# A change to a kernel

A Trainium2 kernel in Tile for eight cores. Each change is traced through the code before it is run; then its result is given, and at the end why.

## The inputs

From the reference program:

~~~python
kernel_name = 'mk_prb_d1_jaxref_r8_c470a9'
~~~

The reference program's inputs, by name, type and shape, before any split over the cores:

~~~text
L0_attn_x: bfloat16 [16, 512, 128]
L0_attn_Wq: bfloat16 [128, 1024]
L0_attn_Wk: bfloat16 [128, 1024]
L0_attn_Wv: bfloat16 [128, 1024]
L0_attn_Wo: bfloat16 [1024, 128]
L0_attn_bo: bfloat16 [128]
L0_attn_rel_pos_bias: bfloat16 [16, 128]
L0_ffn_wqkv: bfloat16 [2, 128, 1536]
L0_ffn_q_scale: bfloat16 [2, 64]
L0_ffn_k_scale: bfloat16 [2, 64]
L0_ffn_wo: bfloat16 [2, 512, 128]
L0_ffn_ln_g: bfloat16 [2, 128]
L0_ffn_ln_b: bfloat16 [2, 128]
L0_ffn_w1: bfloat16 [2, 128, 682]
L0_ffn_b1: bfloat16 [2, 682]
L0_ffn_w2: bfloat16 [2, 341, 128]
L0_ffn_b2: bfloat16 [2, 128]
~~~

## The kernel

This version passes the check below.

~~~python
import numpy as np
import ml_dtypes
from concourse import mybir
import concourse.bass as bass
from concourse.libnrt import PhysicalAddress, get_dma_mask_from_physical, logical_to_physical_core_id
A = mybir.AluOpType
AF = mybir.ActivationFunctionType
BF = mybir.dt.bfloat16
F32 = mybir.dt.float32
NEG = -30000.0
def input_shard_spec():
    return {"L0_attn_x": (("core_a", "core_b", "hbm"), None, None)}
def _consts():
    c = {}
    c["ident"] = np.eye(128)
    c["center"] = np.eye(128) - 1.0 / 128
    c["mean"] = np.full((128, 128), 1.0 / 128)
    r = np.arange(128)[:, None] - 64
    q = np.arange(64)[None, :]
    ok = (r <= q) & (q <= r + 64)
    m = np.where(ok, 0.0, NEG)
    m0 = np.where(ok & (r >= 0), 0.0, NEG)
    c["mask"] = np.concatenate([m0] + [m] * 7, axis=1)
    sel = np.zeros((128, 4, 128))
    for j in range(4):
        for p in range(128):
            for o in range(128):
                if o // 8 == j * 4 + p // 32:
                    sel[p, j, o] = 1.0
    c["sel"] = sel.reshape(128, 512)
    n, dh = 512, 64
    half_idx = np.arange(0, dh, 2, dtype=np.float32)
    inv_freq = (1.0 / 10000.0 ** (half_idx / dh)).astype(np.float32)
    t = np.arange(n, dtype=np.float32)
    fr = t[:, None] * inv_freq[None, :]
    base = (half_idx + 0.4 * dh) / (1.4 * dh)
    power = (t - n // 2) / 32.0
    sc = base[None, :] ** power[:, None]
    cos, sin = np.cos(fr), np.sin(fr)
    for nm, a in (("cq", cos * sc), ("sq", sin * sc), ("ck", cos / sc), ("sk", sin / sc)):
        c[nm] = np.tile(a.T, (4, 1))
    offs, parts, o = {}, [], 0
    for k, v in c.items():
        offs[k] = (o, v.shape[1])
        parts.append(v)
        o += v.shape[1]
    return offs, np.concatenate(parts, axis=1).astype(ml_dtypes.bfloat16)
def kernel(tc, ins, outs):
    nc = tc.nc
    out = outs[0]
    x = ins["L0_attn_x"]
    offs, cnp = _consts()
    cdram = nc.inline_tensor(cnp, name="kconst")
    NC = cnp.shape[1]
    SMALL = offs["cq"][0]
    from contextlib import ExitStack
    with ExitStack() as es:
        cp = es.enter_context(tc.sbuf_pool(name="const", bufs=1))
        wp = es.enter_context(tc.sbuf_pool(name="work", bufs=2))
        pS = es.enter_context(tc.psum_pool(name="psS", bufs=2))
        pF = es.enter_context(tc.psum_pool(name="psF", bufs=2))
        def stile(shape=(128, 2, 512), dt=F32):
            return pS.tile([*shape], dt, name="s", tag="s")
        def ftile(shape=(128, 2, 512), dt=F32):
            return pF.tile([*shape], dt, name="f", tag="f")
        def nosync(frm, to):
            tc.add_manual_dep(frm, to.name, mybir.DependencyInfo(mybir.DependencyClass.NoSync, mybir.DependencyReason.DATA), reason="table order")
        def act(*a, **k):
            i = nc.scalar.activation(*a, **k)
            ins = getattr(i, "ins", i)
            return ins
        pes = ExitStack()
        pp = pes.enter_context(tc.sbuf_pool(name="pro", bufs=1))
        nc.scalar.preload_act_table_set("natural_log_exp_and_others")
        xt = pp.tile([128, 8, 128], BF, name="xt")
        nc.sync.dma_start(out=xt[:].rearrange("p (b m) c -> p b m c", b=2), in_=x[:, :, :].rearrange("b (p m) c -> p b m c", m=4))
        cs = cp.tile([128, SMALL], BF, name="cs")
        ct = pp.tile([128, NC - SMALL], BF, name="ct")
        nc.scalar.dma_start(out=cs[:, :SMALL], in_=cdram[:, :SMALL])
        def C(k):
            o, n = offs[k]
            return cs[:, o:o + n] if o < SMALL else ct[:, o - SMALL:o - SMALL + n]
        wraw = []
        wvf = []
        for l in range(2):
            wraw.append(pp.tile([128, 1024], BF, name=f"wraw{l}"))
            wvf.append(cp.tile([128, 512], BF, name=f"wvf{l}"))
        wq = cp.tile([128, 1024], BF, name="wq")
        wk = cp.tile([128, 1024], BF, name="wk")
        wv = cp.tile([128, 1024], BF, name="wv")
        nc.sync.dma_start(out=wraw[0][:], in_=ins["L0_ffn_wqkv"][0, :, 0:1024])
        nc.scalar.dma_start(out=wv[:], in_=ins["L0_attn_Wv"][:, :])
        nc.sync.dma_start(out=wvf[0][:], in_=ins["L0_ffn_wqkv"][0, :, 1024:1536])
        nc.scalar.dma_start(out=wq[:], in_=ins["L0_attn_Wq"][:, :])
        nc.sync.dma_start(out=wk[:], in_=ins["L0_attn_Wk"][:, :])
        nc.sync.dma_start(out=ct[:], in_=cdram[:, SMALL:])
        rows = pp.tile([32, 128], BF, name="rows")
        nc.vector.memset(rows[:], 0.0)
        relb = cp.tile([16, 128], BF, name="relb")
        for ti, nm in enumerate(("L0_ffn_q_scale", "L0_ffn_k_scale")):
            src = ins[nm][:, :].rearrange("l (f d) -> (l f) d", f=2).unsqueeze(1).to_broadcast([4, 4, 32])
            nc.sync.dma_start(out=rows[ti * 4:ti * 4 + 4, :].rearrange("r (h d) -> r h d", h=4), in_=src)
        nc.sync.dma_start(out=rows[8:10, :], in_=ins["L0_ffn_ln_g"][:, :])
        nc.sync.dma_start(out=rows[10:12, :], in_=ins["L0_ffn_ln_b"][:, :])
        nc.sync.dma_start(out=rows[12:14, :], in_=ins["L0_ffn_b2"][:, :])
        b1v = ins["L0_ffn_b1"][:, :].rearrange("l (a j) -> (l a) j", a=2)
        for k, n in enumerate((128, 128, 85)):
            nc.sync.dma_start(out=rows[14 + k * 4:18 + k * 4, 0:n], in_=b1v[:, k * 128:k * 128 + n])
        nc.sync.dma_start(out=relb[:], in_=ins["L0_attn_rel_pos_bias"][:, :])
        nc.sync.dma_start(out=wraw[1][:], in_=ins["L0_ffn_wqkv"][1, :, 0:1024])
        nc.sync.dma_start(out=wvf[1][:], in_=ins["L0_ffn_wqkv"][1, :, 1024:1536])
        w1a = pp.tile([128, 2, 682], BF, name="w1a")
        nc.sync.dma_start(out=w1a[:], in_=ins["L0_ffn_w1"][:, :, :].rearrange("l p c -> p l c"))
        w1s = [w1a[:, 0], w1a[:, 1]]
        wo2, w2s = [], []
        for l in range(2):
            t = cp.tile([128, 4, 128], BF, name=f"wo2{l}")
            nc.sync.dma_start(out=t[:], in_=ins["L0_ffn_wo"][l, :, :].rearrange("(k p) c -> p k c", p=128))
            wo2.append(t)
            t = cp.tile([128, 3, 128], BF, name=f"w2{l}")
            nc.sync.dma_start(out=t[:, 0:2, :], in_=ins["L0_ffn_w2"][l, 0:256, :].rearrange("(k p) c -> p k c", p=128))
            nc.sync.dma_start(out=t[:85, 2, :], in_=ins["L0_ffn_w2"][l, 256:341, :])
            w2s.append(t)
        wo = cp.tile([128, 8, 128], BF, name="wo")
        nc.sync.dma_start(out=wo[:], in_=ins["L0_attn_Wo"][:, :].rearrange("(k p) c -> p k c", p=128))
        bob = cp.tile([128, 2, 128], BF, name="bob")
        nc.sync.dma_start(out=bob[:, 0, :], in_=ins["L0_attn_bo"][:].partition_broadcast(128))
        nc.sync.dma_start(out=bob[:, 1, :], in_=ins["L0_ffn_b2"][1, :].partition_broadcast(128))
        gath = [nc.dram_tensor(f"gath{b}", [8, 128, 512], BF) for b in range(2)]
        zt = cp.tile([128, 64], BF, name="zt")
        nc.gpsimd.memset(zt[:], 0.0)
        def zero_gath(b, after):
            i = nc.sync.dma_start(out=gath[b][:, :, :].flatten().rearrange("(q k f) -> q k f", q=128, f=64), in_=zt[:].unsqueeze(1).to_broadcast([128, 64, 64]))
            nosync(getattr(i, "ins", i), getattr(after, "ins", after))
        ident = C("ident")
        eps5 = cp.tile([128, 1], F32, name="eps5")
        nc.vector.memset(eps5[:], 1e-5)
        eps30 = cp.tile([128, 1], F32, name="eps30")
        nc.vector.memset(eps30[:], 1e-30)
        st = cp.tile([128, 8, 6], F32, name="st")
        mv = cp.tile([128, 8, 2], F32, name="mv")
        for t in range(8):
            nc.vector.bn_stats(out=st[:, t, :], in_=xt[:, t, :])
        for t in range(8):
            nc.vector.bn_aggr(out=mv[:, t, :], in_=st[:, t, :])
        lv = cp.tile([128, 8], F32, name="lv")
        rs = cp.tile([128, 8], F32, name="rs")
        act(lv[:], mv[:, :, 1], AF.Ln, bias=eps5[:, 0:1])
        act(rs[:], lv[:], AF.Exp, scale=-0.5)
        xn = pp.tile([128, 8, 128], BF, name="xn")
        for t in range(8):
            nc.vector.tensor_scalar(out=xn[:, t, :], in0=xt[:, t, :], scalar1=mv[:, t, 0:1], scalar2=rs[:, t:t + 1],
                                    op0=A.subtract, op1=A.mult)
        xnT = cp.tile([128, 1024], BF, name="xnT")
        hT0 = cp.tile([128, 2, 512], BF, name="hT")
        hT = [hT0, hT0]
        nc.gpsimd.memset(hT0[64:128, :, 0:1], 0.0)
        xnp = ftile([128, 1024], BF)
        for t in range(8):
            nc.tensor.transpose(xnp[:, t * 128:(t + 1) * 128], xn[:, t, :], ident)
        nc.vector.tensor_copy(xnT[:].rearrange("c (b p m) -> c b p m", b=2, m=4), xnp[:].rearrange("c (b m p) -> c b p m", b=2, m=4))
        def shift_into(dst, src, b, eng):
            eng.tensor_copy(dst[0:64, b, :], src[0:64, b * 512:(b + 1) * 512])
            eng.tensor_copy(dst[64:128, b, 1:512], src[64:128, b * 512:b * 512 + 511])
        shift_into(hT[0], xnT, 0, nc.vector)
        shift_into(hT[0], xnT, 1, nc.vector)
        cvp = stile([128, 32], BF)
        nc.tensor.transpose(cvp[:], rows[:], ident[0:32, 0:32])
        cv = cp.tile([128, 32], F32, name="cv")
        nc.vector.tensor_copy(cv[:], cvp[:])
        ncv = cp.tile([128, 8], F32, name="ncv")
        nc.vector.tensor_scalar(out=ncv[:], in0=cv[:, 0:8], scalar1=-1.0, scalar2=None, op0=A.mult)
        lnbb = cp.tile([128, 2], BF, name="lnbb")
        nc.vector.tensor_copy(lnbb[:], cv[:, 10:12])
        lngf = cv[:, 8:10]
        b2f = cv[:, 12:14]
        wqk = []
        tabs = []
        w1p = []
        b1p = []
        for l in range(2):
            t = cp.tile([128, 2, 2, 2, 128], BF, name=f"wqk{l}")
            for ty in range(2):
                for g in range(2):
                    nc.gpsimd.tensor_copy(
                        t[:, ty, g].rearrange("p f (h d) -> p f h d", h=4),
                        wraw[l][:, ty * 512 + g * 256:ty * 512 + g * 256 + 256].rearrange("p (h f d) -> p f h d", h=4, f=2))
            wqk.append(t)
            tt = cp.tile([128, 2, 2, 2, 512], BF, name=f"tab{l}")
            for ty, (cn, sn) in enumerate((("cq", "sq"), ("ck", "sk"))):
                nc.vector.tensor_scalar(out=tt[:, ty, 0, 0, :], in0=C(cn), scalar1=cv[:, ty * 4 + l * 2:ty * 4 + l * 2 + 1], scalar2=None, op0=A.mult)
                nc.vector.tensor_scalar(out=tt[:, ty, 0, 1, :], in0=C(cn), scalar1=cv[:, ty * 4 + l * 2 + 1:ty * 4 + l * 2 + 2], scalar2=None, op0=A.mult)
                nc.vector.tensor_scalar(out=tt[:, ty, 1, 0, :], in0=C(sn), scalar1=ncv[:, ty * 4 + l * 2 + 1:ty * 4 + l * 2 + 2], scalar2=None, op0=A.mult)
                nc.vector.tensor_scalar(out=tt[:, ty, 1, 1, :], in0=C(sn), scalar1=cv[:, ty * 4 + l * 2:ty * 4 + l * 2 + 1], scalar2=None, op0=A.mult)
            tabs.append(tt)
        HB = [(0, 128), (128, 128), (256, 85)]
        for l in range(2):
            bp = stile([128, 6])
            nc.vector.memset(bp[:], 0.0)
            for ag in range(2):
                for k, (o, n) in enumerate(HB):
                    nc.tensor.matmul(bp[:n, ag * 3 + k:ag * 3 + k + 1], w1s[l][:, ag * 341 + o:ag * 341 + o + n],
                                     lnbb[:, l:l + 1], start=True, stop=True)
            bb = cp.tile([128, 6], F32, name=f"b1p{l}")
            nc.vector.tensor_tensor(out=bb[:].rearrange("p (a k) -> p a k", a=2), in0=bp[:].rearrange("p (a k) -> p a k", a=2), in1=cv[:, 14:26].rearrange("p (k l a) -> p l a k", k=3, l=2)[:, l], op=A.add)
            b1p.append(bb)
            t = cp.tile([128, 682], BF, name=f"w1p{l}")
            nc.vector.tensor_scalar(out=t[:], in0=w1s[l], scalar1=lngf[:, l:l + 1], scalar2=None, op0=A.mult)
            w1p.append(t)
        xb = cp.tile([128, 8, 128], F32, name="xb")
        nc.gpsimd.tensor_tensor(out=bob[:, 0, :], in0=bob[:, 0, :], in1=bob[:, 1, :], op=A.add)
        nc.gpsimd.tensor_tensor(out=xb[:], in0=xt[:], in1=bob[:, 0:1, :].to_broadcast([128, 8, 128]), op=A.add)
        nb0 = cp.tile([16, 1], F32, name="nb0")
        nc.vector.tensor_scalar(out=nb0[:], in0=relb[:, 0:1], scalar1=-1.0 / 64, scalar2=None, op0=A.mult)
        erow = cp.tile([16, 384], BF, name="erow")
        nc.vector.memset(erow[:, 0:128], 1.0)
        nc.vector.memset(erow[:, 256:384], 0.0)
        act(erow[:, 128:256], relb[:], AF.Exp, scale=1.0 / 64, bias=nb0[:, 0:1])
        escr = nc.dram_tensor("escr", [16, 384], BF)
        nc.sync.dma_start(out=escr[:, :], in_=erow[:])
        EB = cp.tile([128, 16, 256], BF, name="EB")
        hank = bass.AP(tensor=escr, offset=0, ap=[[1, 128], [384, 16], [1, 256]])
        nc.sync.dma_start(out=EB[:], in_=hank)
        KP = [cp.tile([128, 2, 2, 576], BF, name=f"KP{b}") for b in range(2)]
        QP = [cp.tile([128, 2, 2, 512], BF, name=f"QP{b}") for b in range(2)]
        VO = [cp.tile([128, 4, 8, 65], BF, name=f"VO{b}") for b in range(2)]
        VE = [cp.tile([128, 4, 8, 65], BF, name=f"VE{b}") for b in range(2)]
        VA = cp.tile([128, 8, 16, 65], BF, name="VA")
        for b in range(2):
            nc.gpsimd.memset(KP[b][:, :, :, 0:64], 0.0)
            nc.gpsimd.memset(VO[b][:, :, :, 64:65], 1.0)
            nc.gpsimd.memset(VE[b][0:64, 0, :, :], 0.0)
        nc.gpsimd.memset(VA[:, :, :, 64:65], 1.0)
        pes.close()
        cp2 = es.enter_context(tc.sbuf_pool(name="const2", bufs=1, reuse_waits="tile"))
        x1 = cp2.tile([128, 1024], BF, name="x1T")
        x1T = [x1, x1]
        x2T = [cp2.tile([128, 1024], BF, name="x2T")]
        gT2 = cp.tile([128, 3, 2, 512], BF, name="gT")
        OT0 = cp2.tile([128, 8, 512], BF, name="OTA")
        OTA = [OT0, OT0]
        def normalize(o, dst, tag):
            rc = wp.tile([128, 2, 4, 1], F32, name=tag, bufs=3)
            nc.vector.reciprocal(rc[:], o[:, :, :, 64:65])
            nc.vector.tensor_tensor(out=dst.rearrange("p m (h d) -> p h m d", h=2), in0=o[:, :, :, 0:64],
                                    in1=rc[:].to_broadcast([128, 2, 4, 64]), op=A.mult)
        def oview(t):
            return t[:, :, 0:260].rearrange("p h (m d) -> p h m d", m=4)
        rnd = {}
        def ffn_qkv(l, b):
            h = hT0[:, b, :]
            XS = {}
            SQS = {}
            for ty in range(2):
                for g in range(2):
                    X = wp.tile([128, 2, 512], BF, name="X", bufs=5)
                    SQ = wp.tile([128, 2, 512], BF, name="SQ", bufs=3)
                    XS[ty, g] = X
                    SQS[ty, g] = SQ
                    p = ftile()
                    for f in range(2):
                        nc.tensor.matmul(p[:, f, :], wqk[l][:, ty, g, f, :], h, start=True, stop=True)
                    act(X[:], p[:], AF.Copy)
                    nc.vector.tensor_tensor(out=SQ[:], in0=X[:], in1=X[:], op=A.mult)
                    yield
            for mm in range(2):
                p = ftile()
                for m in range(2):
                    nc.tensor.matmul(p[:, m, :], h[:, (mm * 2 + m) * 128:(mm * 2 + m + 1) * 128], wvf[l][:], start=True, stop=True)
                act(VO[b][:, mm * 2:mm * 2 + 2, :, 0:64], p[:].rearrange("p m (h d) -> p m h d", h=8), AF.Copy)
                yield
            pn = ftile()[:, 0, :]
            i = 0
            for ty in range(2):
                for g in range(2):
                    for f in range(2):
                        nc.tensor.matmul(pn, C("sel")[:, (ty * 2 + g) * 128:(ty * 2 + g + 1) * 128], SQS[ty, g][:, f, :],
                                         start=(i == 0), stop=(i == 7))
                        i += 1
            nc.sync.dma_start(out=VE[b][64:128, :], in_=VO[b][0:64, :])
            nc.sync.dma_start(out=VE[b][0:64, 1:4], in_=VO[b][64:128, 0:3])
            yield
            ln = wp.tile([128, 512], F32, name="ln", bufs=1)
            act(ln[:], pn, AF.Ln, bias=eps30[:, 0:1])
            rn = wp.tile([128, 512], BF, name="rn", bufs=2)
            act(rn[:], ln[:], AF.Exp, scale=-0.5)
            nc.vector.tensor_scalar(out=rn[:], in0=rn[:], scalar1=1e12, scalar2=None, op0=A.min)
            RN = wp.tile([128, 4, 512], BF, name="RN", bufs=2)
            for j in range(4):
                rnd[l, b] = nc.sync.dma_start(out=RN[:, j, :], in_=rn[j * 32:j * 32 + 32:8, :].unsqueeze(1).to_broadcast([4, 32, 512]))
            for g in range(2):
                for ty in range(2):
                    Xv = XS[ty, g][:]
                    XH = XS[ty, g]
                    nc.vector.tensor_tensor(out=XH[:], in0=Xv, in1=RN[:, ty * 2 + g:ty * 2 + g + 1, :].to_broadcast([128, 2, 512]), op=A.mult)
                    m1 = wp.tile([128, 2, 512], BF, name="m1", bufs=1)
                    m2 = wp.tile([128, 2, 512], BF, name="m2", bufs=1)
                    nc.vector.tensor_tensor(out=m1[:], in0=XH[:], in1=tabs[l][:, ty, 0], op=A.mult)
                    nc.vector.tensor_tensor(out=m2[:], in0=XH[:, ::-1, :], in1=tabs[l][:, ty, 1], op=A.mult)
                    dst = QP[b][:, g] if ty == 0 else KP[b][:, g, :, 64:576]
                    (nc.gpsimd if g else nc.vector).tensor_tensor(out=dst, in0=m1[:], in1=m2[:], op=A.add)
        def ffn_attn(l, b):
            O = wp.tile([128, 4, 512], BF, name="Of", bufs=2)
            Pj = {}
            def sim(g, hp):
                S = ftile()
                for h in range(2):
                    nc.tensor.matmul(S[:, h, :], ident, C("mask"), start=True, stop=False)
                for w in range(8):
                    for f in range(2):
                        for hh in range(2):
                            h = hp * 2 + hh
                            nc.tensor.matmul(S[:, hh, w * 64:w * 64 + 64],
                                             KP[b][32 * h:32 * h + 32, g, f, w * 64:w * 64 + 128],
                                             QP[b][32 * h:32 * h + 32, g, f, w * 64:w * 64 + 64],
                                             start=False, stop=(f == 1 and w == 7), tile_position=(32 * h, 0))
                P = wp.tile([128, 2, 512], BF, name="Pf", bufs=3)
                act(P[:], S[:], AF.Exp, scale=8.0)
                Pj[g, hp] = P
            def pv(g, hp):
                P = Pj.pop((g, hp))
                o = oview(ftile())
                for hh in range(2):
                    hd = g * 4 + hp * 2 + hh
                    for w in range(8):
                        V = VE[b] if w % 2 == 0 else VO[b]
                        nc.tensor.matmul(o[(w % 2) * 64:(w % 2) * 64 + 64, hh, w // 2, :], P[:, hh, w * 64:w * 64 + 64],
                                         V[:, w // 2, hd, :], start=True, stop=True)
                normalize(o, O[:, :, (g * 4 + hp * 2) * 64:(g * 4 + hp * 2 + 2) * 64], "rcf")
            js = [(g, hp) for g in range(2) for hp in range(2)]
            sim(*js[0])
            yield
            for i in range(1, 4):
                sim(*js[i])
                yield
                pv(*js[i - 1])
                yield
            pv(*js[3])
            yield
            yield from ffn_o(l, b, O)
        def ffn_o(l, b, O):
            OT = O
            tp = ftile([128, 4, 512], BF)
            for k in range(4):
                for m in range(4):
                    nc.tensor.transpose(tp[:, k, m * 128:(m + 1) * 128], O[:, m, k * 128:(k + 1) * 128], ident)
            nc.vector.tensor_copy(OT[:, 0:2, :], tp[:, 0:2, :])
            act(OT[:, 2:4, :], tp[:, 2:4, :], AF.Copy)
            yield
            y = ftile()[:, 0, :]
            for k in range(4):
                nc.tensor.matmul(y, wo2[l][:, k, :], OT[:, k, :], start=(k == 0), stop=(k == 3))
            res = xnT if l == 0 else x2T[0]
            nc.vector.tensor_tensor(out=x1[:, b * 512:(b + 1) * 512], in0=y, in1=res[:, b * 512:(b + 1) * 512], op=A.add)
            shift_into(h20, x1, b, nc.vector)
            yield
        h20 = cp.tile([128, 2, 512], BF, name="h2")
        nc.gpsimd.memset(h20[64:128, :, 0:1], 0.0)
        hns = cp.tile([128, 2, 512], BF, name="hns")
        def ffn_ln(l, b):
            hv = ftile()
            hc, va = hv[:, 0, :], hv[:, 1, :]
            nc.tensor.matmul(hc, C("center"), h20[:, b, :], start=True, stop=True)
            sq = wp.tile([128, 512], BF, name="lsq", bufs=1)
            act(sq[:], hc, AF.Square)
            nc.tensor.matmul(va, C("mean"), sq[:], start=True, stop=True)
            ln = wp.tile([128, 512], F32, name="ln", bufs=1)
            act(ln[:], va, AF.Ln, bias=eps5[:, 0:1])
            rstd = wp.tile([128, 512], BF, name="rstd", bufs=1)
            act(rstd[:], ln[:], AF.Exp, scale=-0.5)
            nc.vector.tensor_tensor(out=hns[:, b, :], in0=hc, in1=rstd[:], op=A.mult)
            yield
        def ffn_mlp(l, b):
            T1 = ftile()
            T2 = ftile()
            pgs = [T1[:, 0, :], T1[:, 1, :], T2[:, 0, :]]
            for k, (o, n) in enumerate(HB):
                mm = nc.tensor.matmul(pgs[k][:n, :], w1p[l][:, 341 + o:341 + o + n], hns[:, b, :], start=True, stop=True)
            for k, (o, n) in enumerate(HB):
                pg = pgs[k]
                gi = act(gT2[:n, k, b, :], pg[:n, :], AF.Gelu, bias=b1p[l][:n, 3 + k:4 + k])
                if k == 0:
                    nosync(gi, getattr(mm, "ins", mm))
                else:
                    nosync(gi, gp)
                gp = gi
            t = nc.scalar.preload_act_table_set("natural_log_exp_and_others")
            t = getattr(t, "ins", t)
            nosync(t, gi)
            yield
            T3 = ftile()
            pas = [T2[:, 1, :], T3[:, 0, :], T3[:, 1, :]]
            for k, (o, n) in enumerate(HB):
                pa = pas[k]
                nc.tensor.matmul(pa[:n, :], w1p[l][:, o:o + n], hns[:, b, :], start=True, stop=True)
                nc.vector.scalar_tensor_tensor(out=gT2[:n, k, b, :], in0=pa[:n, :], scalar=b1p[l][:n, k:k + 1], in1=gT2[:n, k, b, :],
                                               op0=A.add, op1=A.mult)
            yield
            if l == 0:
                y = ftile()[:, 0, :]
                for k, (o, n) in enumerate(HB):
                    nc.tensor.matmul(y, w2s[l][:n, k, :], gT2[:n, k, b, :], start=(k == 0), stop=(k == 2))
                nc.vector.scalar_tensor_tensor(out=x2T[0][:, b * 512:(b + 1) * 512], in0=y, scalar=b2f[:, l:l + 1],
                                               in1=x1[:, b * 512:(b + 1) * 512], op0=A.add, op1=A.add)
                shift_into(hT0, x2T[0], b, nc.vector)
                yield
        def attn_v(t):
            p = stile()
            for hf in range(2):
                nc.tensor.matmul(p[:, hf, :], xnT[:, t * 128:(t + 1) * 128], wv[:, hf * 512:(hf + 1) * 512], start=True, stop=True)
            act(VA[:, t, :, 0:64], p[:].rearrange("p f (h d) -> p (f h) d", h=8), AF.Copy)
        Ps = {}
        QKs = {}
        def attn_qk(b, pr):
            QK = wp.tile([128, 2, 512], BF, name="QK", bufs=2)
            QKs[b, pr] = QK
            p = stile()
            for i, w in enumerate((wq, wk)):
                nc.tensor.matmul(p[:, i, :], w[:, pr * 128:(pr + 1) * 128], xnT[:, b * 512:(b + 1) * 512], start=True, stop=True)
                if i:
                    act(QK[:, i, :], p[:, i, :], AF.Copy)
                else:
                    nc.vector.tensor_copy(QK[:, i, :], p[:, i, :])
        SEGS = [[(0, 512, 0)], [(1, 384, 0), (3, 128, 384)], [(2, 256, 0)]]
        def attn_s(b, pr, i):
            QK = QKs[b, pr]
            if i == 0:
                Ps[b, pr] = wp.tile([128, 2, 3, 512], BF, name="Pa", bufs=3)
            P = Ps[b, pr]
            S = stile()
            tot = 0
            for kb, n, o in SEGS[i]:
                tot += n
                for h in range(2):
                    nc.tensor.matmul(S[:, h, o:o + n], QK[64 * h:64 * h + 64, 1, kb * 128:(kb + 1) * 128],
                                     QK[64 * h:64 * h + 64, 0, kb * 128:kb * 128 + n], start=True, stop=True)
            act(P[:, :, i, 0:tot], S[:, :, 0:tot], AF.Exp, scale=1.0 / 64)
            if i == 1:
                nc.vector.tensor_tensor(out=P[:, :, 1, 384:512], in0=P[:, :, 1, 384:512], in1=EB[:, pr * 2:pr * 2 + 2, 255:127:-1], op=A.mult)
            if i == 2:
                eb = EB[:, pr * 2:pr * 2 + 2, ::-1]
                nc.gpsimd.tensor_tensor(out=P[:, :, :, 0:256], in0=P[:, :, :, 0:256],
                                        in1=eb.unsqueeze(2).to_broadcast([128, 2, 3, 256]), op=A.mult)
        OAs = {}
        def attn_pv(b, pr):
            P = Ps.pop((b, pr))
            OA = wp.tile([128, 4, 128], BF, name="OA", bufs=2)
            OAs[b, pr] = OA
            o = oview(stile())
            for h in range(2):
                hd = pr * 2 + h
                for qt in range(4):
                    for kb in range(qt + 1):
                        if kb < 3:
                            lt = P[:, h, kb, (qt - kb) * 128:(qt - kb + 1) * 128]
                        else:
                            lt = P[:, h, 1, 384:512]
                        nc.tensor.matmul(o[:, h, qt, :], lt, VA[:, b * 4 + kb, hd, :], start=(kb == 0), stop=(kb == qt))
            normalize(o, OA[:], "rca")
        def attn_tp(b, pr):
            OA = OAs.pop((b, pr))
            tp = stile([128, 512], BF)
            for m in range(4):
                nc.tensor.transpose(tp[:, m * 128:(m + 1) * 128], OA[:, m, :], ident)
            nc.vector.tensor_copy(OT0[:, pr, :], tp[:])
        ot = [cp.tile([128, 512], BF, name=f"outt{b}") for b in range(2)]
        def attn_out(b):
            y = stile([128, 4, 128])
            for m in range(4):
                for k in range(8):
                    nc.tensor.matmul(y[:, m, :], OT0[:, k, m::4], wo[:, k, :], start=(k == 0), stop=(k == 7))
            nc.vector.tensor_tensor(out=xb[:, b * 4:b * 4 + 4, :], in0=y[:], in1=xb[:, b * 4:b * 4 + 4, :], op=A.add)
        def final(b):
            y = ftile([128, 4, 128])
            for m in range(4):
                ops = [(gT2[:n, k, b, m::4], w2s[1][:n, k, :]) for k, (o, n) in enumerate(HB)]
                ops += [(x1[:, b * 512 + m:(b + 1) * 512:4], ident)]
                for i, (l_, r_) in enumerate(ops):
                    nc.tensor.matmul(y[:, m, :], l_, r_, start=(i == 0), stop=(i == len(ops) - 1))
            nc.vector.tensor_tensor(out=ot[b][:].rearrange("p (m c) -> p m c", m=4), in0=y[:], in1=xb[:, b * 4:b * 4 + 4, :], op=A.add)
        pairs = [(b, pr) for b in range(2) for pr in range(8)]
        outdone = [False, False]
        def attn_units():
            attn_qk(*pairs[0])
            yield
            for t in range(4):
                attn_v(t)
                yield
            for i in range(16 + 2):
                if i + 1 < 16:
                    attn_qk(*pairs[i + 1])
                    yield
                if i < 16:
                    attn_s(*pairs[i], 0)
                    yield
                    attn_s(*pairs[i], 1)
                    yield
                if i >= 2:
                    attn_pv(*pairs[i - 2])
                    yield
                if i < 16:
                    attn_s(*pairs[i], 2)
                    yield
                if i >= 2:
                    b, pr = pairs[i - 2]
                    attn_tp(b, pr)
                    yield
                    if pr == 7:
                        attn_out(b)
                        outdone[b] = True
                        yield
                if 2 <= i < 6:
                    attn_v(4 + i - 2)
                    yield
        def ffn_units(b):
            for l in range(2):
                yield from ffn_qkv(l, b)
                yield from ffn_attn(l, b)
                yield from ffn_ln(l, b)
                yield from ffn_mlp(l, b)
        outv = out[:, :, :].rearrange("(r b) t c -> b r (t c)", b=2)
        def gather(cc, b):
            for arm in tc.SwitchCoreId([mybir.EngineType.Pool], n=512):
                node = arm.node_id_4
                phys = [logical_to_physical_core_id(arm.logical - arm.logical % 8 + r, node, trn_type="TRN2") for r in range(8)]
                rank = arm.logical % 8
                to = PhysicalAddress.from_phys(phys[0], node_id=node)
                cc.remote_dma(gath[b][rank, :, :], ot[b][:], remote_sem=cc.sems[b], pid=to.pnc, routing_id=to.rid,
                              dma_engine_mask=get_dma_mask_from_physical(phys[rank], phys[0]))
                if rank == 0:
                    tot = sum(bin(get_dma_mask_from_physical(p, phys[0])).count("1") for p in phys)
                    cc.wait_inc(cc.sems[b], tot, acquire=[gath[b][:, :, :]])
        def store(b):
            i = nc.sync.dma_start(out=outv[b], in_=gath[b][:, :, :].rearrange("r p f -> r (p f)"))
            after = rnd[1, 1]
            nosync(getattr(i, "ins", i), getattr(after, "ins", after))
        au, f0, f1 = attn_units(), ffn_units(0), ffn_units(1)
        def steps(g, n=1):
            for _ in range(n):
                if next(g, "end") == "end":
                    return False
            return True
        steps(f0, 12)
        while steps(f0):
            steps(f1)
        while steps(f1):
            pass
        zero_gath(0, rnd[0, 1])
        zero_gath(1, rnd[0, 1])
        while not outdone[0]:
            steps(au)
        final(0)
        with tc.collective(replica_groups=[list(range(8))], shared_outs=[g_[:, :, :] for g_ in gath], sems=2) as cc:
            cc.wait_entry_barrier(synchronizes=[g_[:, :, :] for g_ in gath])
            gather(cc, 0)
            store(0)
            while steps(au):
                pass
            final(1)
            gather(cc, 1)
            store(1)
~~~

## The check

Each version is built for the chip and then run in the instruction-level simulator with its race detector on. The run must end, and the outputs must be finite and agree with the reference within bounds. A version can fail by a data race, a semaphore race, a deadlock, NaN or inf, wrong values, a read of memory that it has not written, or a refusal by the build. The simulator fills memory that was never written with NaN and refuses most reads of bytes that still belong to an earlier tile. Tile gives a tile its slot at its first write; tiles of one tag take their slots in the order in which the code first writes them, while other ready work may be reordered; a deadlock over slots is found when the kernel is built.

## Change 1, to the kernel above

~~~diff
--- before.py
+++ after.py
@@ -540,7 +540,7 @@
                 if next(g, "end") == "end":
                     return False
             return True
-        steps(f0, 12)
+        steps(f0, 7)
         while steps(f0):
             steps(f1)
         while steps(f1):
~~~

### Trace

1. One hunk: `steps(f0, 12)` becomes `steps(f0, 7)`. No operand, shape, semaphore or pool changes. What moves is the program order of `f0` against `f1`; the tags that both streams write include `f` (PSUM, 2 slots), `X` (5), `SQ` (3), `Pf` (3), `Of` (2), `ln`, `m1`, `m2` (1 each), `rn`, `RN` (2), `rcf` (3).

2. Yields of one layer: `ffn_qkv` has 4 for `(ty, g)`, 2 for `mm`, 1 after the `pn` matmuls, so 7. `ffn_attn` has 1 + 6 + 1 (steps 8 to 15), `ffn_o` 2 (16, 17), `ffn_ln` 1 (18), `ffn_mlp` 3 when l=0 (19 to 21). Layer 1 runs 22 to 41. The old lead ended after `pv` of job 1; the new one stops with `pn` accumulated and its reader `act(ln[:], pn, AF.Ln, ...)` still to come.

3. New order: f0 8, f1 1, f0 9, f1 2, up to f0 15, f1 8; f0 22, f1 15; f0 29, f1 22; f0 41, f1 34. At f0's end, f1 continues alone. In general f0 k+7 precedes f1 k.

4. Tag `X`: does f1 ask for a sixth slot while f0's four are still needed later in the code? X lives from step 1 to the `m2` product in the tail, which is in step 8. f1 1 follows f0 8 in code, so every reader of f0's X precedes it. For layer 1, f0 22 follows f1 14, and f1 22 follows f0 29. At most four belong to one unfinished set; the lead of 7 just separates them.

5. Tag `SQ`: four tiles share three slots, so `SQ[1,1]` needs the release of `SQ[0,0]` by the first `pn` matmuls, later in code. Can that close a cycle? For f1, `SQ[1,1]` is in step 4 and `pn` in step 7; between come f0 12 (pv), 13 (sim), 14 (pv) and two VO tiles in tag `f`. The pv tiles need DVE `normalize`, which does not read SQ and may be ordered ahead of the unready SQ write; the sim tile and the VO tiles leave by `act`. `X[1,1]` needs no SQ slot, so its PSUM tile drains by `act`. Then `pn` gets a slot, matmuls 0 and 1 free `SQ[0,0]`, `SQ[1,1]` is written, and matmuls 6 and 7 follow. No cycle.

6. Tag `f`: which tiles span a yield? Only `pn` (7 to 8) and `T2` (19 to 20). Between f1 7 and f1 8 stands f0 15, one tile for `pv`: it takes the other slot and leaves by `normalize`. Between f0 28 and f0 29 stands f1 21, one `y` tile. Between f1 28 and 29 stands f0 36, again one.

7. The `T2` span: f0 19 writes T1 and T2, f1 12 adds one `pv` tile, f0 20 asks for T3. T1 leaves after gelus 0 and 1; the pv tile can use it. `T2[:, 1, :]` depends on neither pv nor T3, so T2 drains too. Between f1 19 and 20 stands f0 27, one VO tile released by an ACT copy. The pattern closes equally, and at layer 1 f0 40 and 41 enclose f1 33.

8. Tag `Pf`: each stream holds two during sims, and two streams would want four of three. f0's last `pv` is step 15 and f1's first `sim` is step 8, right after it. In layer 1, f0 36 precedes f1 29, and f1 15 precedes f0 29. There is no overlap of unfinished sets.

9. Tag `Of`: f0 writes first at step 10 and reads last at 17; f1's 10 follows f0 17. Two slots suffice. `ln`, `m1`, `m2`, `rn`, `RN`, `rcf` have all uses inside one step.

10. Shared full tiles: `hT0`, `x1`, `x2T`, `h20`, `hns`, `gT2` are indexed by `b`, and KP, QP, VO, VE are separate per `b`. Does any read precede its writer? Each stream's own order is unchanged, and no stream reads the other's half before the joint end.

11. ACT tables: could f0's Gelu meet f1's Exp? f0 19 now sits near f1 12. The ScalarE page of the Trainium skill says the back end puts a load before every activation that needs one, so an Exp between gelus costs time. The `nosync` edges point to earlier instructions, giving no cycle among themselves.

12. `rnd[0, 1]` and `rnd[1, 1]` are set before `zero_gath` and `store`; the collective is untouched.

13. The riskiest access is f1's `SQ[1,1]` and `pn` amid f0's attention tiles; step 5 closes it, since f0's `normalize` needs no SQ. Forecast: the version passes, with slot deadlock the remaining risk.

Verdict before the run: it passes the check (chance of passing: 90 in 100).

### Result

The version passed the check.

## Why change 1 passed

A near version deadlocked:

~~~text
concourse.bass_interp.DeadlockException: Deadlock detected!
Tile X_349 (needed by I-354, InstActivation from kernel.py::69) is waiting for a slot of tag 'X' (without tag= or offset=, a tile's tag is its name) of pool 'work' (bufs=5); all of that tag's slots are held by X_314, X_321, X_328, X_335, X_342.
Tile f_365 (needed by I-366, InstMatmult from kernel.py::262) is waiting for a slot of tag 'f' (without tag= or offset=, a tile's tag is its name) of pool 'psF' (bufs=2); all of that tag's slots are held by f_351, f_358.
[cut]
~~~

From that version to this one:

~~~diff
--- before.py
+++ after.py
@@ -541,5 +541,5 @@
                     return False
             return True
-        steps(f0, 0)
+        steps(f0, 7)
         while steps(f0):
             steps(f1)
~~~

The fragile place is tag `X`, with `bufs=5`, while one `ffn_qkv` keeps four `X` tiles from its projection steps to the `m2` product after its seventh yield. Two interleaved streams want eight.

With `steps(f0, 7)`, `f0` step 8, which holds the last reads of its four tiles, precedes `f1` step 1 in the code. In layer 1, `f0` 22 follows `f1` 14 and `f1` 22 follows `f0` 29. So one unfinished set of four is open at a time.

With `steps(f0, 0)` the streams alternate: f0, f1, f0, f1, f0 take the five slots (`X_314` to `X_342`), and `f1`'s third tile, `X_349`, is the sixth. I-354, its copy out of PSUM, waits. `f_351` is then likely that copy's source, and `f_358` the next projection's, whose `X` is queued behind; both `f` slots stay held, so `f_365` and I-366 wait.

The held `X` tiles are released only after `RN`, which needs `pn`, a later `f` tile. That closes the cycle. The rule that tags take slots in first-write order comes from the check's text; the holders come from the message.

On a chip. No chip run of this version is shown, and a pass in the simulator leaves that open.

The trace in hindsight. Step 4 decided it: it placed the four reads in step 8 and showed that `f1` 1 follows `f0` 8. The recount of 21 yields in layer 0 and 41 in all agrees with steps 2 and 3.



Step 5 follows `SQ[1,1]` by hand only for `f1` in layer 0. For `f0` in layer 1 the tiles between step 25 and `pn` at 28 are `f1`'s 18 to 20 and `f0`'s own VO tiles, and none of them reads an SQ tile. Step 13 ranks `SQ` riskiest, while the near run names `X`; step 4 had closed that too. The pass settles the doubts over `SQ`, `pn` and `T2` slots for this order. The gelu and exp order of step 11 costs time only.

To carry over. When the lead between two interleaved generators changes, count the live tiles of each tag from first write to last read across both streams, and check that whatever frees a held slot does not itself need a slot queued behind the waiting tile.
